# A change to a kernel

A Trainium2 kernel in raw Bass. Each change is traced through the code before it is run; then its result is given, and at the end why.

## The inputs

From the reference program:

~~~python
kernel_name = 'mk_gnn_ffn_d2_gnn_r16_6e0166'
~~~

The reference program's inputs, by name, type and shape:

~~~text
x: float32 [6250, 256]
src: int32 [100000]
dst: int32 [100000]
edge_attr_64: float32 [100000, 64]
edge_weight: float32 [100000]
L0_gnn_w_self: float32 [256, 256]
L0_gnn_w_neigh: float32 [256, 256]
L0_ffn_sW1: float32 [256, 256]
L0_ffn_sb1: float32 [256]
L0_ffn_sW2: float32 [256, 128]
L0_ffn_sb2: float32 [128]
L0_ffn_sW3: float32 [128, 256]
L0_ffn_sb3: float32 [256]
L0_ffn_eW1: float32 [4, 256, 128]
L0_ffn_eb1: float32 [4, 128]
L0_ffn_eW2: float32 [4, 128, 64]
L0_ffn_eb2: float32 [4, 64]
L0_ffn_eW3: float32 [4, 64, 256]
L0_ffn_eb3: float32 [4, 256]
L0_ffn_gW: float32 [256, 4]
L0_ffn_gb: float32 [4]
L1_gnn_u: float32 [64, 128]
L1_gnn_W1: float32 [448, 512]
L1_gnn_b1: float32 [512]
L1_gnn_W2: float32 [512, 256]
L1_gnn_b2: float32 [256]
L1_ffn_Wg: float32 [8, 256]
L1_ffn_bg: float32 [8]
L1_ffn_W1: float32 [8, 1024, 256]
L1_ffn_b1: float32 [8, 1024]
L1_ffn_W2: float32 [8, 256, 1024]
L1_ffn_b2: float32 [8, 256]
~~~

## The kernel

This version passes the check below. Parts that the changes do not touch are left out, as marked.

~~~python
import concourse.bass as bass
from concourse import mybir
from contextlib import ExitStack
import itertools
import math
P = 128
D = 256
N = 6250
NT = -(-N // P)
NP = NT * P
G = 7
NG = NT // G
E = 100000
RUN = 4
NC = -(-E // (P * RUN)) * RUN
EP = NC * P
PAD_KEY = NP
NB = NT + 1
RUNS = NC // RUN
SLOTS = 7
ITS = RUNS // SLOTS
assert ITS * SLOTS == RUNS
QC = 112
QJ = NC // QC
COL_PARTS = ((0, 4), (4, QJ))
IDX_PARTS = (0, 3, SLOTS)
HALF_B = 25
X_PARTS = ((0, 1), (1, 3), (3, NG))
assert QC * QJ == NC
STEP4 = 16
HALF4 = 4
NI4 = -(-(-(-E // (P * RUN)) + NT - 1) // STEP4) * STEP4
IJ = -(-NI4 // P)
AHEAD = 4
COUNT_ITS = 7
FIRST = 96
RANKS = 4
UNTIL = 200
# ... lines 39 to 44 stand in the diff
assert NRANK >= NT + 1
EA = 64
ER = EA + 2
RING = 8
assert NC + P <= 2 * 512
NX = 8
HX = 1024
W = 2 * P
NWIDE = -(-(2 * NP - NX * (W - 1)) // W)
NBLK = (2 * NP - NWIDE * W + NX * (P - 1)) // P
NBLK += NBLK % 2
NTAB = NWIDE + 2 + NBLK + 2
SPARE = NBLK + 2 - (2 * NP - NWIDE * W) // P
assert NWIDE % 2 == 0 and SPARE * P >= 2 * W and W == D
CAP = NP + P
ED = D + 1 + NX
assert NG % 2 == 1
# ... lines 62 to 68 left out
ds = bass.ds
class Chain:
    def __init__(self, engine, sem, base=0):
        self.engine, self.sem, self.base, self.n = engine, sem, base, 0
    def add(self, instruction):
        self.n += 1
        instruction.then_inc(self.sem, 1)
    def sync(self):
        self.engine.wait_ge(self.sem, self.base + self.n)
def wide(v, n):
    return v[:, :].unsqueeze(2).to_broadcast([P, G, n])
# ... lines 80 to 82 left out
assert sum(PAIRS, ()) == sum(FOURS, ()) == tuple(range(G))
XN_PARTS = (range(0, 4), range(4, G))
assert NB % 5 == 0
HALVES = ((0, 4 * P), (4 * P, G * P))
SC = 28
# ... lines 88 to 90 left out
SPENT = tuple(tuple(sum(1 for b in range((h + 1) * SC // EACH) if b % TURNS == turn) for turn in range(TURNS)) for h in range(2))
QUARTERS = NC // SC // NG
assert QUARTERS == 4 and QUARTERS * SC * NG == NC and 4 * SC // EACH == 28
assert NC % (2 * SC) == 0 and SC % EACH == 0 and 2 * SC % (TURNS * EACH) == 0
H5_BASE, A5_BASE, T5_BASE = NG * 4, NG * 2, NG * 2
def build(nc, a, out):
    ctx = ExitStack()
    def sb(name, shape, dt=f32, scope=None):
        return (scope or ctx).enter_context(nc.sbuf_tensor(name, shape, dt))
    def sem(name):
        return ctx.enter_context(nc.semaphore(name))
    def dram(name, shape, dt=f32):
        return nc.dram_tensor(name, shape, dt, kind="Internal").ap()
    with ctx:
        xn_d = dram("xn_rows", [NP, D])
        edges_d = dram("sorted_edges", [EP, ER])
        item_d = dram("item_rows", [2, NI4 + P], i32)
        xd_d = dram("dispatched", [NX * CAP + SPARE * P, ED])
        hx_d = dram("hidden_parts", [NG * P, 4 * G * P])
        psum = ctx.enter_context(nc.psum_tensor("psum", [P, 8, 512], f32))
        ident = sb("ident", [P, P])
        iota_r = sb("iota_r", [P, P])
        upper = sb("upper", [P, P])
        ones = sb("ones", [P, P])
        xr = sb("xr", [P, NT, D])
        rstd = sb("rstd", [P, NT])
        nmr = sb("nmr", [P, NT])
        sd = sb("sd", [P, G])
        eps = sb("eps", [P, 1])
        early = ctx.enter_context(ExitStack())
        pos_i = sb("pos_i", [P, NC], i32, early)
        acc = sb("acc", [P, NB, D], f32, early)
        s_const = sem("constants")
        s_x = [sem(f"x_loaded{g}") for g in range(len(X_PARTS))]
        s_dst = sem("dst_loaded")
# ... lines 126 to 146 left out
        def alone(engine):
            engine.sem_inc(s_turn, 1)
        def normalise(dve, own, x, g, ln, s_var, s_sd, s_rstd):
            nc.vector.memset(ln["nil"][:, 2:3], 0.0)
            for k in range(G):
                last = nc.vector.bn_stats(ln["stats"][:, k, :], x[:, ds(g * G + k, 1), :].squeeze(1))
# ... lines 153 to 165 left out
        def banks(first, width):
            return psum[:, first:first + -(-width // 512), :].rearrange("p b n -> p (b n)")[:, 0:width]
        def top_two(own, gt, g1, rev, n):
            for v, o, eq, sc, key, src in (("v1", "o1", "eq", "sc", "k1", "g"), ("v2", "o2", "eq2", "sc2", "k2", "g2")):
# ... lines 170 to 176 left out
                own.add(nc.vector.tensor_tensor(gt[sc][:, :, :], gt[eq][:, :, :], rev[:, 0:n].unsqueeze(1).to_broadcast([P, G, n]), ALU.mult))
# ... lines 178 to 189 left out
        with ExitStack() as ph:
            it_src = sb("it_src", [P, NC], i32, ph)
            dst_c = sb("dst_c", [P, NC], f32, ph)
            w_c = sb("w_c", [P, NC], f32, ph)
            rows = sb("rows", [P, SLOTS * RUN, D], f32, ph)
            shared = sb("shared", [P, 5 * QJ * P], f32, ph)
            hot = shared[:, 0:RING * RUN * P].rearrange("p (u c n) -> p u c n", u=RING, c=RUN)
            raw_f = shared[0:QC, 0:3 * QJ * P].rearrange("p (n j e) -> p n j e", n=3, j=QJ)
            raw_i = shared[0:QC, 3 * QJ * P:5 * QJ * P].bitcast(i32).rearrange("p (n j e) -> p n j e", n=2, j=QJ)
            idx = sb("idx", [P, SLOTS * RUN], i32, ph)
            tile_b0 = sb("tile_b0", [P, NI4 + AHEAD], f32, ph)
            row_i = sb("row_i", [1, 4, NI4 + AHEAD], i32, ph)
            row4_i = sb("row4_i", [1, 2, NI4 + P], i32, ph)
            iota_i = sb("iota_i", [P, P], i32, ph)
            dst_i = sb("dst_i", [P, NC], i32, ph)
            src_i = sb("src_i", [P, NC], i32, ph)
            dst_f = sb("dst_f", [P, NC], f32, ph)
            src_f = sb("src_f", [P, NC], f32, ph)
            junk = sb("junk", [P, NC], f32, ph)
            junk2 = sb("junk2", [P, NC], f32, ph)
# ... lines 210 to 225 left out
            ddif = sb("ddif", [P, NT], f32, ph)
            geq = sb("geq", [P, IJ, NT], f32, ph)
            prod = sb("prod", [P, IJ, NT], f32, ph)
# ... lines 229 to 239 left out
            kb = sb("kb", [P, NC], f32, ph)
            halves = [j[:, :].bitcast(bf16).rearrange("p (h c) -> p h c", h=2) for j in (junk, junk2)]
            kept = psum[:, RING - 2:RING, :].rearrange("p b n -> p (b n)")
            mask, iota_p = kept[:, 0:NC], kept[:, NC:NC + P]
            rank, pos = dst_f, sb("pos", [P, NC], f32, ph)
            def bank(u):
                return u if u < RING - 2 else u - AHEAD
            def evicted(u):
                return u + 1 + AHEAD if bank(u) in (RING - 2 - AHEAD, RING - 1 - AHEAD) else u + 1
# ... lines 249 to 257 left out
            with nc.Block() as block:
                @block.sync
                def _(sp):
# ... lines 261 to 268 left out
                    for g in range(NG):
                        for h, tiles in enumerate(XN_PARTS):
                            sp.wait_ge(s_xn, g * G + tiles[-1] + 1)
                            first = (g * G + tiles[0]) * P
                            sp.dma_start(xn_d[first:first + len(tiles) * P, :].rearrange("(t p) d -> p t d", p=P),
                                         xn_st[:, tiles[0]:tiles[-1] + 1, :]).then_inc(s_xst[h], 16)
                    sp.sem_inc(s_free0, SLOTS)
                    sp.wait_ge(s_row, 1)
                    with sp.Fori(0, ITS) as it:
                        for u in range(SLOTS):
                            done = sp.value_load(row_i[0:1, 3, ds(it * SLOTS + u, 1)], min_val=1, max_val=NI4 + RING)
                            sp.wait_ge(s_mm, done)
                            sp.sem_inc(s_free0, 1)
                    sp.wait_ge(s_row, 2)
                    sp.dma_start(item_d.unsqueeze(0), row4_i[:, :, :]).then_inc(s_rst, 16)
                    sp.wait_ge(s_rst, 16)
                @block.gpsimd
                def _(pool):
                    own = Chain(pool, s_const)
                    own.add(pool.memset(ident[:, :], 0.0))
                    own.add(pool.memset(ones[:, :], 1.0))
# ... lines 290 to 296 left out
                    own.add(pool.affine_select(out=ident[:, :], in_=ident[:, :], compare_op=ALU.not_equal,
                                               fill=1.0, base=0, pattern=[[-1, P]], channel_multiplier=1))
                    own.add(pool.affine_select(out=upper[:, :], in_=ones[:, :], compare_op=ALU.is_gt,
# ... lines 300 to 303 left out
                    with pool.Fori(0, ITS) as it:
                        for u in range(SLOTS):
# ... lines 306 to 310 left out
                            for c in range(u * RUN, (u + 1) * RUN):
# ... lines 312 to 315 left out
                def _(act):
                    act.wait_ge(s_own, 2)
                    act.wait_ge(s_const, 7)
                    act.dma_start(xd_d[NX * CAP:NX * CAP + SPARE * P, :].rearrange("(r p) d -> p r d", p=P),
                                  zero[:, :].unsqueeze(1).to_broadcast([P, SPARE, ED])).then_inc(s_xdz, 16)
# ... lines 321 to 324 left out
                    def normalised(g):
                        act.wait_ge(s_ln, g + 1)
                        for h, tiles in enumerate(XN_PARTS):
                            if g > 0:
                                act.wait_ge(s_xst[h], 16 * g)
                            for k in tiles:
# ... lines 331 to 339 left out
                    def indices(part, first):
                        c0, c1 = IDX_PARTS[part] * RUN, IDX_PARTS[part + 1] * RUN
                        nc.scalar.activation(idx[:, c0:c1], it_src[:, ds(first + c0, c1 - c0)], ACT.Copy).then_inc(s_idx, 1)
# ... lines 343 to 357 left out
                    def weigh(it, u):
                        act.wait_ge(s_const, 1)
                        act.wait_ge(s_gat[u], it * (16 * RUN) + 16 * RUN)
                        for c in range(RUN):
                            row = rows[:, u * RUN + c, :]
                            last = nc.scalar.activation(row, row, ACT.Copy, scale=w_c[:, ds((it * SLOTS + u) * RUN + c, 1)])
                        last.then_inc(s_got, 1)
                    with act.Fori(0, COUNT_ITS) as it:
                        for u in range(SLOTS):
                            weigh(it, u)
                            if u + 1 in IDX_PARTS:
                                indices(IDX_PARTS.index(u + 1) - 1, (it + 1) * (SLOTS * RUN))
                            source_count(it * SLOTS + u + 1)
                    with act.Fori(COUNT_ITS, ITS - 1) as it:
                        for u in range(SLOTS):
                            weigh(it, u)
                            if u + 1 in IDX_PARTS:
                                indices(IDX_PARTS.index(u + 1) - 1, (it + 1) * (SLOTS * RUN))
# ... lines 376 to 379 left out
                def _(dve):
                    own = Chain(dve, s_own)
                    dve.sem_inc(s_acc, RING)
# ... lines 383 to 392 left out
                    own.add(nc.vector.memset(row_i[:, :, NI4:NI4 + AHEAD], 1))
                    own.add(nc.vector.memset(row4_i[:, :, NI4:NI4 + P], 0))
                    own.add(nc.vector.memset(tile_b0[:, NI4:NI4 + AHEAD], 0.0))
# ... lines 396 to 401 left out
                    dve.sem_inc(s_sgn, 1)
                    def columns(n, to):
                        for h, (j0, j1) in enumerate(COL_PARTS):
                            dve.wait_ge(s_et, 2 * n + h + 1)
                            here = psum[:, 2 * n + h, 0:(j1 - j0) * QC]
                            if n == 0:
                                last = nc.vector.tensor_scalar(to[:, j0 * QC:j1 * QC], here, float(NP - 1), None, ALU.min)
                            else:
                                last = nc.vector.tensor_copy(to[:, j0 * QC:j1 * QC], here)
                            last.then_inc(s_ec, 1)
                    for g in range(NG):
# ... lines 413 to 422 left out
                        dve.sem_inc(s_var, 1)
# ... lines 424 to 442 left out
                    def item_tables(runs_per_item):
# ... lines 444 to 458 left out
                        own.add(nc.vector.tensor_tensor(geq[:, :, :], iend[:, 0:NT].unsqueeze(1).to_broadcast([P, IJ, NT]),
                                                        item_f[:, :].unsqueeze(2).to_broadcast([P, IJ, NT]), ALU.is_le))
# ... lines 461 to 464 left out
                        own.add(nc.vector.tensor_tensor(ddif[:, :], dif[:, 1:NB], dif[:, 0:NT], ALU.subtract))
                        own.sync()
                        own.add(nc.vector.tensor_tensor(prod[:, :, :], geq[:, :, :],
                                                        ddif[:, :].unsqueeze(1).to_broadcast([P, IJ, NT]), ALU.mult))
# ... lines 469 to 473 left out
                        own.add(nc.vector.tensor_scalar(tab[:, 1, :], tab[:, 1, :], float(RUNS - 1), None, ALU.min))
# ... lines 475 to 477 left out
                    own.add(nc.vector.tensor_scalar(upper_half, upper_half, float(NC), 0.5, ALU.add, ALU.mult))
                    own.sync()
                    dve.sem_inc(s_cum, 1)
# ... lines 481 to 483 left out
                    item_tables(P * RUN)
                    own.add(nc.vector.tensor_scalar(sev_i[:, :], tab[:, 1, :], 9363.0, None, ALU.mult))
                    own.add(nc.vector.tensor_tensor(upto[:, :, :], item_f[:, :].unsqueeze(2).to_broadcast([P, IJ, NB]),
# ... lines 487 to 500 left out
                    dve.sem_inc(s_tab, 1)
# ... lines 502 to 506 left out
                    dve.sem_inc(s_row, 1)
# ... lines 508 to 512 left out
                    def table(row, at):
                        return nc.values_load_multi_w_load_instructions(
                            row_i[0:1, row, ds(at, AHEAD)], [mybir.EngineType.DVE], min_val=row, max_val=NB - 1 if row == 0 else RUNS,
                            skip_runtime_bounds_check_because="tiles and runs are clamped to the last")[1]
                    def onehots(i, u, run):
                        dve.wait_ge(s_mm, i + 1)
                        nc.vector.scalar_tensor_tensor(
                            hot[:, u, :, :], iota_p.unsqueeze(1).to_broadcast([P, RUN, P]), tile_b0[:, ds(i, 1)],
                            dst_c[:, ds((run - 1) * RUN, RUN)].unsqueeze(2).to_broadcast([P, RUN, P]), ALU.add, ALU.is_equal).then_inc(s_hot, 1)
                    def products(first, half):
                        tiles = table(0, first + half * AHEAD)
                        runs = table(1, first + half * AHEAD + AHEAD)
                        for k in range(AHEAD):
                            u = half * AHEAD + k
                            onehots(first + u + AHEAD, (u + AHEAD) % RING, runs[k])
                            dve.wait_ge(s_mm, first + u + RING + 1)
                            dve.wait_ge(s_acc, first + u + RING)
                            there = acc[:, ds(tiles[k], 1), :].squeeze(1)
                            nc.vector.tensor_tensor(there, there, psum[:, bank(u), 0:D], ALU.add).then_inc(s_acc, 1)
                    runs = table(1, 0)
# ... lines 533 to 537 left out
                    dve.wait_ge(s_acc, RING + FIRST)
# ... lines 539 to 543 left out
                    dve.sem_inc(s_cum, 1)
# ... lines 545 to 551 left out
                    dve.sem_inc(s_tab, 1)
# ... lines 553 to 555 left out
                    dve.sem_inc(s_row, 1)
                    dve.sem_inc(s_rank, 1)
# ... lines 558 to 580 left out
                def _(pe):
                    pe.sem_inc(s_mm, RING)
# ... lines 583 to 595 left out
                    nc.tensor.matmul(psum[:, 6, 0:NB + 1], ones[:, :], cum[:, 0, :], start=True, stop=True).then_inc(s_off, 1)
                    pe.wait_ge(s_ec, 6)
                    def in_rows(bank, kinds):
                        for n, k in enumerate(kinds):
                            for j in range(IJ):
                                at = (n * IJ + j) * P
# ... lines 602 to 609 left out
                    def products(it):
                        for half in range(2):
                            at = it * RING + half * AHEAD
                            slots = nc.values_load_multi_w_load_instructions(
                                row_i[0:1, 2, ds(at, AHEAD)], [mybir.EngineType.PE], min_val=0, max_val=(SLOTS - 1) * RUN,
                                skip_runtime_bounds_check_because="a slot is a run's number modulo SLOTS")[1]
                            for k in range(AHEAD):
                                u = half * AHEAD + k
                                pe.wait_ge(s_hot, it * RING + u + 1)
                                pe.wait_ge(s_acc, it * RING + evicted(u))
                                run = pe.value_load(row_i[0:1, 1, ds(at + k, 1)], min_val=1, max_val=RUNS)
                                pe.wait_ge(s_got, run)
                                for c in range(RUN):
                                    last = nc.tensor.matmul(psum[:, bank(u), 0:D], hot[:, u, c, :], rows[:, ds(slots[k] + c, 1), :].squeeze(1),
                                                            start=c == 0, stop=c == RUN - 1)
                                last.then_inc(s_mm, 1)
# ... lines 626 to 644 left out
        with ExitStack() as ph3:
# ... lines 646 to 710 left out
            with nc.Block() as block:
                @block.sync
                def _(sp):
# ... lines 714 to 716 left out
                    for dst, src in (
# ... lines 718 to 726 left out
                        (b3[4:5, :], a["sb3"].unsqueeze(0)),
                        (gw[:, :, :], a["gW"].rearrange("(c p) n -> p c n", p=P)),
                        (gb[:, :], a["gb"].unsqueeze(0)),
                        (b1[:, 0:2], a["sb1"].rearrange("(m p) -> p m", p=P)),
                        (b1[:, 2:6], a["eb1"].rearrange("e p -> p e")),
                        (b2[:, 0:1], a["sb2"].unsqueeze(1)),
# ... lines 733 to 738 left out
                    with sp.Fori(0, NC // SC // 2 - 1) as it:
# ... lines 740 to 744 left out
                def _(pool):
# ... lines 746 to 756 left out
                    def behind_dense(g, first, k):
                        if k in (0, 2) and not first:
# ... lines 759 to 780 left out
                    def scatter(g, first):
                        for q in range(QUARTERS):
# ... lines 783 to 785 left out
                            at = ds(g * (QUARTERS * SC) + q * SC, SC)
                            pool.tensor_copy(sidx[:, h, :], pos_i[:, at]).then_inc(s_side, 1)
                            pool.wait_ge(s_side, g * QUARTERS + q + 1)
                            alone(pool)
                            for c in range(SC):
                                batch = (q * SC + c) // EACH
                                turn = batch % TURNS
                                if c % EACH == 0:
                                    behind_dense(g, first, batch)
                                    if not (first and batch < TURNS):
                                        pool.wait_ge(s_sca[turn], (g * (QUARTERS // 2 * PER_TURN) + batch // TURNS) * (16 * EACH))
                                        alone(pool)
                                pool.indirect_dma_start(
                                    out=edges_d, out_offset=bass.IndirectOffsetOnAxis(ap=sidx[:, h, c:c + 1], axis=0),
                                    in_=stage[:, h, c, :], in_offset=None).then_inc(s_sca[turn], 16)
                    scatter(0, True)
                    with pool.Fori(1, NG) as g:
                        scatter(g, False)
                    for turn in range(TURNS):
                        pool.wait_ge(s_sca[turn], 16 * EACH * PER_TURN * (NC // SC // 2))
                @block.scalar
                def _(act):
                    act.wait_ge(s_w3, 16 * 18)
                    act.wait_ge(s_c3, 7)
                    act.sem_inc(s_t2, 1)
                    act.sem_inc(s_hx, 1)
                    with act.Fori(0, NG) as g:
                        act.wait_ge(s_const, 1)
                        act.wait_ge(s_t2, g * 2 + 1)
                        for j, ks in enumerate(PAIRS):
                            for k in ks:
                                t = g * G + k
                                nc.scalar.activation(xs[:, k, 0:D], xr[:, ds(t, 1), :].squeeze(1), ACT.Identity,
                                                     bias=nmr[:, ds(t, 1)], scale=rstd[:, ds(t, 1)])
                                last = nc.scalar.activation(xs[:, k, D:2 * D], acc[:, ds(t, 1), :].squeeze(1), ACT.Copy)
# ... lines 821 to 833 left out
                        for ks in FOURS:
                            for k in ks:
                                last = nc.scalar.activation(xs[:, k, 0:D], xr[:, ds(g * G + k, 1), :].squeeze(1), ACT.Identity,
# ... lines 837 to 853 left out
                        for ks in FOURS:
                            for k in ks:
                                last = nc.scalar.activation(xs[:, k, 0:D], xr[:, ds(g * G + k, 1), :].squeeze(1), ACT.Identity,
# ... lines 857 to 865 left out
                def _(pe):
                    pe.wait_ge(s_w3, 16 * 18)
                    pe.wait_ge(s_c3, 7)
                    pe.sem_inc(s_x2, 1)
                    pe.sem_inc(s_hc5, 1)
                    with pe.Fori(0, NG) as g:
                        def transposes(j):
# ... lines 873 to 875 left out
                            for k in PAIRS[j]:
                                for c in range(4):
                                    last = nc.tensor.transpose(psum[:, 4 + k % 4, c * P:(c + 1) * P], xs[:, k, c * P:(c + 1) * P], ident[:, :])
                            last.then_inc(s_t1, 1)
                        def products(j):
                            pe.wait_ge(s_t1c, g * 4 + j + 1)
                            for k in PAIRS[j]:
                                for c in range(4):
                                    w = (w_self if c < 2 else w_neigh)[:, c % 2, :]
                                    last = nc.tensor.matmul(psum[:, k // 2, k % 2 * D:(k % 2 + 1) * D], tT[:, k % 4, c, :], w,
                                                            start=c == 0, stop=c == 3)
                            last.then_inc(s_gnn, 1)
# ... lines 888 to 896 left out
                        products(0)
                        transposes(2)
                        products(1)
                        transposes(3)
                        products(2)
                        products(3)
                        for r, ks in enumerate(FOURS):
                            pe.wait_ge(s_y, g * 2 + r + 1)
                            for k in ks:
                                for c in range(2):
                                    at = k % 2 * D + c * P
                                    last = nc.tensor.transpose(psum[:, 4 + k // 2, at:at + P], xs[:, k, c * P:(c + 1) * P], ident[:, :])
# ... lines 909 to 914 left out
                        def logits(ks):
                            for k in ks:
# ... lines 917 to 919 left out
                                last = nc.tensor.matmul(psum[:, 0, k * 4:k * 4 + 4], ones[0:1, :], gb[:, :], start=False, stop=True)
# ... lines 921 to 940 left out
                        for n, (c0, c1) in enumerate(HALVES):
                            for k in range(c0 // P, c1 // P):
                                last = nc.tensor.transpose(psum[0:5, n, k * P - c0:(k + 1) * P - c0], cf[:, k, :], ident[:, :])
# ... lines 944 to 951 left out
                        for ks in FOURS:
                            for k in ks:
                                there = psum[:, 4 + k // 2, k % 2 * D:(k % 2 + 1) * D]
                                for m in range(3):
                                    nc.tensor.matmul(there, h2[:, m, k * P:(k + 1) * P], w3[:, m, :], start=m == 0, stop=False)
                                last = nc.tensor.matmul(there, cfT[:, k * P:(k + 1) * P], b3[:, :], start=False, stop=True)
                            last.then_inc(s_y3, 1)
                        for r, ks in enumerate(FOURS):
                            pe.wait_ge(s_a5, g * 2 + r + 1)
                            for k in ks:
                                for c in range(2):
                                    at = k % 2 * D + c * P
                                    last = nc.tensor.transpose(psum[:, k // 2, at:at + P], xs[:, k, c * P:(c + 1) * P], ident[:, :])
# ... lines 965 to 971 left out
                def _(dve):
                    dve.wait_ge(s_c3, 7)
                    nc.vector.tensor_copy(rev[:, :], rev_i[:, :]).then_inc(s_own3, 1)
                    with dve.Fori(0, NG) as g:
                        own = Chain(dve, s_own3, 1 + g * DENSE0_OWN)
                        def turned(bank, ks):
                            here = banks(bank + ks[0] // 2, len(ks) * D).rearrange("p (k c n) -> p c k n", c=2, n=P)
                            there = yT[:, :, ks[0] * P:(ks[-1] + 1) * P].rearrange("p c (k n) -> p c k n", n=P)
                            return nc.vector.tensor_copy(there, here)
# ... lines 981 to 992 left out
                        for k in range(G):
                            x = xr[:, ds(g * G + k, 1), :].squeeze(1)
# ... lines 995 to 1037 left out
                        assert own.n == DENSE0_OWN, own.n
# ... lines 1039 to 1048 left out
        s_free = sem("moe_dispatch_done")
        s_pad = sem("moe_filled")
        s_sum = sem("rows_stored_out")
        s_dp = [sem(f"moe_slot_moved{k}") for k in range(G)]
        with ExitStack() as ph4:
            sums = sb("sums", [P, NB, P], f32, ph4)
            aggT = sums[0:EA + 1, :, :]
            rcount = sb("rcount", [P, NB], f32, ph4)
            s_own4 = sem("later_vector_own")
            s_one = sem("l1_onehot_ready")
            s_prd = sem("l1_products")
            s_add = sem("l1_added")
            s_row4 = [sem(f"l1_rows_loaded{u}") for u in range(STEP4)]
            s_deg = sem("l1_degrees_in_psum")
            with ExitStack() as ph5:
                items4 = sb("items4", [2, NI4 + P], i32, ph5)
                tile_bi = sb("tile_bi", [P, NI4 + P], i32, ph5)
# ... lines 1066 to 1078 stand in the diff
                                    skip_runtime_bounds_check_because="a run's number is clamped to the last")[1]
                                for k in range(RING):
                                    u = half * RING + k
# ... lines 1082 to 1105 stand in the diff
                        own = Chain(dve, s_own4)
                        own.add(nc.vector.memset(aggT[:, :, :], 0.0))
                        dve.wait_ge(s_rst, 48)
                        own.add(nc.vector.tensor_scalar(tile_b[:, :], tile_bi[:, :], float(P), None, ALU.mult))
                        own.sync()
                        def onehots(it, u):
                            dve.wait_ge(s_row4[u], it * 16 + 16)
                            dve.wait_ge(s_prd, STEP4 - RING + it * STEP4 + u + 1)
                            nc.vector.scalar_tensor_tensor(
                                hot4[:, u % RING, :, :], iota_r[:, :].unsqueeze(1).to_broadcast([P, RUN, P]), tile_b[:, ds(it * STEP4 + u, 1)],
# ... lines 1116 to 1138 stand in the diff
                gw1e = sb("gw1e", [EA, 4, P], f32, ph6)
                u0 = sb("u0", [P, 1], f32, ph6)
                gb1 = sb("gb1", [P, 4], f32, ph6)
                hbias = sb("hbias", [P, 4], f32, ph6)
                gw2 = sb("gw2", [P, 4, D], f32, ph6)
                gb2 = sb("gb2", [P, D], f32, ph6)
                fg = sb("fg", [P, 2, NX], f32, ph6)
                fbg = sb("fbg", [P, NX], f32, ph6)
                rev5 = sb("rev5", [P, NX], f32, ph6)
                rev5_i = sb("rev5_i", [P, NX], i32, ph6)
                spread = sb("spread", [P, G, P], f32, ph6)
                xs6 = sb("xs6", [P, 3, G, ED], f32, ph6)
                token = sb("token", [P, NT], i32, ph6)
                hx5 = sb("hx5", [P, 4, G * P], f32, ph6)
# ... lines 1153 to 1169 left out
                def part(whole, first, *shape):
                    n = math.prod(shape)
                    names = "abc"[:len(shape)]
                    return whole[:, first:first + n].rearrange(f"p ({' '.join(names)}) -> p {' '.join(names)}",
# ... lines 1174 to 1183 left out
                pad_i, nb_i, nb_s = (part(flat, first, NX).bitcast(i32) for first in itertools.islice(after, 3))
# ... lines 1185 to 1220 left out
                NARROW = NWIDE + 2
                LAST = NX * CAP + (SPARE - 1) * P
# ... lines 1223 to 1238 left out
                with nc.Block() as block:
                    @block.sync
                    def _(sp):
                        with nc.allow_non_contiguous_dma(reason="a few hundred biases"):
                            for dst, src in (
                                (gw1e[:, :, :], a["g_W1"][D:D + EA, :].rearrange("p (m n) -> p m n", n=P)),
                                (gw1u, a["g_W1"][D + EA:D + EA + P, :].rearrange("p (m n) -> p m n", n=P)),
                                (u0[:, :], a["g_u"][0, :].unsqueeze(1)),
# ... lines 1247 to 1256 left out
                        with nc.allow_non_contiguous_dma(reason="the experts' biases by hidden unit"):
# ... lines 1258 to 1263 left out
                        sp.wait_ge(s_x3, NT)
                        sp.dma_start(out["y"][(NT - G) * P:NP, :].rearrange("(t p) d -> p t d", p=P), xr[:, NT - G:NT, :]).then_inc(s_sum, 16)
# ... lines 1266 to 1268 left out
                        sp.wait_ge(s_y6, NT)
                        sp.wait_ge(s_tab, 3)
                        def expert(j):
                            return sp.value_load(etab[0:1, ds(j, 1)], min_val=0, max_val=NX - 1)
                        def weights_of(e, u, signal):
                            sp.dma_start(wide_w[:, u, :, :], a["f_W1"][ds(e, 1), :, :].squeeze(0).rearrange("(c p) n -> p c n", p=P)).then_inc(signal, 16)
                        def load_wide(j, u):
                            first = sp.value_load(rtab[0:1, ds(j, 1)], min_val=0, max_val=LAST - P)
                            sp.dma_start(wide_x[:, u, :, :], xd_d[ds(first, W), :].rearrange("(p h) d -> p h d", h=2)).then_inc(s_in[u], 16)
                        for u in range(2):
                            weights_of(expert(u), u, s_in[u])
                        sp.wait_ge(s_free, NG)
                        for u in range(2):
                            load_wide(u, u)
                        with sp.Fori(0, NWIDE // 2 - 1) as it:
# ... lines 1284 to 1290 left out
                        def load_narrow(j, u):
                            first = sp.value_load(rtab[0:1, ds(j + NARROW, 1)], min_val=0, max_val=LAST)
                            sp.dma_start(xb[:, u, :], xd_d[ds(first, P), :]).then_inc(s_in[u], 16)
                        for u in range(2):
                            sp.wait_ge(s_in[u], 16 * NWIDE)
                            sp.sem_inc(s_in[u], 32)
# ... lines 1297 to 1300 left out
                        with sp.Fori(0, NBLK // 2) as it:
# ... lines 1302 to 1313 left out
                    def _(pool):
                        pool.iota(rev5_i[:, :], pattern=[[-1, NX]], base=NX, channel_multiplier=0).then_inc(s_c5, 1)
                        pool.iota(run_i[:, :], pattern=[[CAP, NX]], base=-1, channel_multiplier=0).then_inc(s_c5, 1)
                        pool.iota(token[:, :], pattern=[[P, NT]], base=0, channel_multiplier=1).then_inc(s_c5, 1)
# ... lines 1318 to 1320 left out
                        def bias(g):
                            x = xr[:, ds(g * G, G), :]
                            pool.tensor_tensor(x, x, gb2[:, :].unsqueeze(1).to_broadcast([P, G, D]), ALU.add).then_inc(s_c5, 1)
                        pool.wait_ge(s_w3, 16 * (18 + 8))
                        for g in range(NG):
                            bias(g)
                        def dispatch(g):
                            pool.wait_ge(s_pl7, g + 1)
                            for k in range(G):
                                for n in range(2):
                                    pool.indirect_dma_start(
                                        out=xd_d, out_offset=bass.IndirectOffsetOnAxis(ap=id6[:, g % 3, n, k:k + 1], axis=0),
                                        in_=xs6[:, g % 3, k, :], in_offset=None).then_inc(s_dp[k], 16)
                        def dispatched(g):
                            for k in range(G):
                                pool.wait_ge(s_dp[k], g * 32 + 32)
# ... lines 1337 to 1343 stand in the diff
                        pool.wait_ge(s_n7, NG + 2)
                        pool.wait_ge(s_pl7, NG + 1)
# ... lines 1346 to 1352 stand in the diff
                            alone(pool)
                            pool.tensor_copy(wide_meta[:, u, :, :], wide_early[:, u, :, :]).then_inc(s_meta, 1)
                        wide_tokens(0, 0)
                        with pool.Fori(0, NWIDE // 2) as it:
                            for u in range(2):
                                j = it * 2 + u
                                wide_tokens(j + 1, 1 - u)
                                for h in range(2):
                                    pool.wait_ge(s_yw, j * 2 + h + 1)
                                    alone(pool)
                                    pool.indirect_dma_start(
                                        out=out["y"], out_offset=bass.IndirectOffsetOnAxis(ap=wide_meta[:, u, h, 0:1].bitcast(i32), axis=0),
                                        in_=wide_y[:, u, h, :], in_offset=None, compute_op=ALU.add).then_inc(s_yo, 16)
                                pool.wait_ge(s_yo, (j + 1) * 32)
# ... lines 1367 to 1372 left out
                        with pool.Fori(0, NBLK // 2) as it:
# ... lines 1374 to 1383 left out
                    def _(act):
# ... lines 1385 to 1388 left out
                        def node_rows(g):
                            for k in range(G):
                                t = g * G + k
                                last = nc.scalar.activation(spread[:, k, :], ident[:, :], ACT.Copy, scale=rcount[:, ds(t, 1)])
# ... lines 1393 to 1399 left out
                        def gate_rows(g):
                            act.wait_ge(s_ln6, g + 1)
                            if g >= 3:
                                act.wait_ge(s_free, g - 2)
                            for k in range(G):
                                nc.scalar.activation(xs6[:, g % 3, k, 0:D], xr[:, ds(g * G + k, 1), :].squeeze(1), ACT.Identity,
# ... lines 1406 to 1438 left out
                        act.sem_inc(s_yb, 1)
                        with act.Fori(0, NWIDE // 2) as it:
                            for u in range(2):
                                j = it * 2 + u
                                e = act.value_load(etab[0:1, ds(j, 1)], min_val=0, max_val=NX - 1)
# ... lines 1444 to 1459 left out
                        with act.Fori(0, NBLK // 2) as it:
                            for u in range(2):
                                j = it * 2 + u
                                e = act.value_load(etab[0:1, ds(j + NARROW, 1)], min_val=0, max_val=NX - 1)
# ... lines 1464 to 1476 left out
                    def _(pe):
# ... lines 1478 to 1481 left out
                        def reciprocals(g):
                            pe.wait_ge(s_a5, A5_BASE + g + 1)
                            for n, (c0, c1) in enumerate(HALVES):
                                nc.tensor.matmul(psum[0:EA, n, 0:c1 - c0], ones[:, 0:EA], spread[:, c0 // P:c1 // P, :].rearrange("p k n -> p (k n)"),
                                                 start=True, stop=True).then_inc(s_t5, 1)
                        def hidden(g):
                            pe.wait_ge(s_tc5, T5_BASE + g * 2 + 2)
                            pe.wait_ge(s_x3, g * G)
                            for q in range(8):
# ... lines 1491 to 1493 left out
                                mean = aggT[0:EA, ds(g * G + c0 // P, (c1 - c0) // P), :].rearrange("p k n -> p (k n)")
                                nc.tensor.matmul(psum[:, 4 + q % 4, 0:c1 - c0], gw1e[:, m, :], mean, start=True, stop=True).then_inc(s_h5, 1)
                        def counts(g):
                            pe.wait_ge(s_n7, g + 1)
                            nc.tensor.matmul(psum[:, 3, 0:NX], ones[:, :], cnt6[:, :], start=True, stop=True)
# ... lines 1499 to 1509 left out
                        def turn(g, k):
# ... lines 1511 to 1513 left out
                            for c in range(2):
                                last = nc.tensor.transpose(psum[:, k % 2, c * P:(c + 1) * P], xs6[:, g % 3, k, c * P:(c + 1) * P], ident[:, :])
# ... lines 1516 to 1555 left out
                        def expert(j):
                            return pe.value_load(etab[0:1, ds(j, 1)], min_val=0, max_val=NX - 1)
                        def wide_transpose(j, u, n):
# ... lines 1559 to 1561 left out
                            for c in range(2):
                                for h in range(2):
                                    last = nc.tensor.transpose(psum[:, 0, c * W + h * P:c * W + (h + 1) * P],
                                                               wide_x[:, u, h, c * P:(c + 1) * P], ident[:, :])
# ... lines 1566 to 1568 left out
                        with pe.Fori(0, NWIDE // 2) as it:
                            for u in range(2):
# ... lines 1571 to 1580 left out
                                for h in range(2):
                                    for m in range(M):
# ... lines 1583 to 1586 left out
                                        last = nc.tensor.matmul(psum[:, 5 + h, 0:D], wide_hT[:, m, h * P:(h + 1) * P],
                                                                fw2[:, ds(e, 1), m, :].squeeze(1), start=m == 0, stop=m == M - 1)
                                    last.then_inc(s_m2, 1)
                        def transpose_x(j, u, n):
                            pe.wait_ge(s_in[u], n + LOADED)
                            pe.wait_ge(s_xc, j + TURNED)
                            for c in range(2):
                                last = nc.tensor.transpose(psum[:, 0, c * P:(c + 1) * P], xb[:, u, c * P:(c + 1) * P], ident[:, :])
# ... lines 1595 to 1606 left out
                        with pe.Fori(0, NBLK // 2) as it:
                            for u in range(2):
# ... lines 1609 to 1611 left out
                                for m in range(M):
                                    last = nc.tensor.transpose(psum[:, 3 + m // 4, m % 4 * P:(m % 4 + 1) * P], hs[:, m * P:(m + 1) * P], ident[:, :])
# ... lines 1614 to 1621 left out
                                for m in range(M):
                                    last = nc.tensor.matmul(psum[:, 5, 0:D], hT[:, m, :], fw2[:, ds(now, 1), m, :].squeeze(1), start=m == 0, stop=m == M - 1)
                                last.then_inc(s_m2, 1)
                    @block.vector
                    def _(dve):
# ... lines 1627 to 1633 left out
                        def node_columns(g):
                            for n, (c0, c1) in enumerate(HALVES):
                                dve.wait_ge(s_t5, T5_BASE + g * 2 + n + 1)
                                mean = aggT[0:EA, ds(g * G + c0 // P, (c1 - c0) // P), :]
                                nc.vector.tensor_tensor(mean, mean, psum[0:EA, n, 0:c1 - c0].rearrange("p (k n) -> p k n", n=P), ALU.mult).then_inc(s_tc5, 1)
# ... lines 1639 to 1644 left out
                        def statistics(g, k):
                            dve.wait_ge(s_x3, g * G + k + 1)
                            last = nc.vector.bn_stats(ln6["stats"][:, k, :], xr[:, ds(g * G + k, 1), :].squeeze(1))
                            if k == G - 1:
                                own.add(last)
                        def node_sums(g, ks):
                            dve.wait_ge(s_c5, g + 7)
                            for k in ks:
                                dve.wait_ge(s_o5, g * G + k + 1)
                                x = xr[:, ds(g * G + k, 1), :].squeeze(1)
# ... lines 1655 to 1669 left out
                        def gates(g):
                            dve.wait_ge(s_lg6, g + 1)
                            nc.vector.tensor_tensor(gt5["g"][:, :, :], psum[:, 2, 0:NX * G].rearrange("p (k e) -> p k e", e=NX),
                                                    fbg[:, :].unsqueeze(1).to_broadcast([P, G, NX]), ALU.add).then_inc(s_gl6, 1)
# ... lines 1674 to 1685 left out
                        def places(g):
# ... lines 1687 to 1693 left out
                            for n, of in enumerate(("o1", "o2")):
                                own.add(nc.vector.tensor_tensor(sel6[:, n, :, :], gt5[of][:, :, :], pos6[:, :, :], ALU.mult))
# ... lines 1696 to 1722 left out
                        own = Chain(dve, s_own4, 4)
# ... lines 1724 to 1778 left out
                        dve.sem_inc(s_tab, 1)
# ... lines 1780 to 1815 left out
                        with dve.Fori(0, NBLK // 2) as it:
                            for u in range(2):
# ... lines 1818 to 1828 left out
                                nc.vector.tensor_tensor(yb[:, u, :], psum[:, 5, 0:D], fb2[:, ds(e, 1), :].squeeze(1), ALU.add).then_inc(s_yb, 1)
# ... lines 1830 to 1864 left out
~~~

## The check

Each version is built for the chip and then run in the instruction-level simulator with its race detector on. The run must end, and the outputs must be finite and agree with the reference within bounds. A version can fail by a data race, a semaphore race, a deadlock, NaN or inf, wrong values, a read of memory that it has not written, or a refusal by the build. The simulator fills memory that was never written with NaN and refuses most reads of bytes that still belong to an earlier tile. The race detector takes semaphore waits and drains, with what follows from them, as order. Queue order serves between TensorE's matmuls and transposes, except in the row-tile case below; on another engine it does not order a compute instruction's write after an earlier compute instruction's read, whatever the distance. It also counts as data races, when nothing orders them, two engines on one PSUM bank and 32-partition quadrant, reads included; two matmuls from different row tiles of one tiling mode into one bank and quadrant; and two Pool instructions in which different Q7 cores both read or both write the same 16 partitions, the cores being counted from each operand's start partition. A wait on an engine's compute instruction covers its earlier compute instructions. Most reads of SBUF or PSUM bytes last written under another tensor's name are refused, padding included.

## Change 1, to the kernel above

~~~diff
--- before.py
+++ after.py
@@ -39,6 +39,8 @@
 NI_A = 248
 assert NI_A % 8 == 0 and FIRST % 8 == 0 and UNTIL % 8 == 0
 assert RUNS + NT - 1 <= NI_A <= NI4
+ITS4 = (RUNS + NT - 1) // STEP4
+assert ITS4 * STEP4 + HALF4 == RUNS + NT - 1
 assert COUNT_ITS * SLOTS + 1 == NT + 1
 assert COUNT_ITS * SLOTS + NT + 1 - SLOTS <= FIRST
 NRANK = RANKS * (UNTIL - FIRST) // 8
@@ -1066,13 +1068,15 @@
                 tile_b = sb("tile_b", [P, NI4 + P], f32, ph5)
                 rows4 = sb("rows4", [P, STEP4, RUN, ER], f32, ph5)
                 hot4 = sb("hot4", [P, RING, RUN, P], f32, ph5)
+                degrees = sb("degrees", [NB, P], f32, ph5)
+                s_deg_in = sem("l1_degrees_moved")
                 with nc.Block() as block:
                     @block.sync
                     def _(sp):
                         sp.dma_start(tile_bi[:, :], item_d[0:1, :].partition_broadcast(P).squeeze(1)).then_inc(s_rst, 16)
                         sp.dma_start(items4[:, :], item_d).then_inc(s_rst, 16)
                         sp.wait_ge(s_rst, 48)
-                        with sp.Fori(0, NI4 // STEP4) as it:
+                        with sp.Fori(0, ITS4) as it:
                             for half in range(2):
                                 runs = nc.values_load_multi_w_load_instructions(
                                     items4[1:2, ds(it * STEP4 + half * RING, RING)], [mybir.EngineType.SP], min_val=0, max_val=NC // RUN - 1,
@@ -1082,24 +1086,33 @@
                                     sp.wait_ge(s_prd, it * STEP4 + u + 1)
                                     sp.dma_start(rows4[:, u, :, :], edges_d[ds(runs[k] * (P * RUN), P * RUN), :].rearrange(
                                         "(p c) f -> p c f", c=RUN)).then_inc(s_row4[u], 16)
+                        runs = nc.values_load_multi_w_load_instructions(
+                            items4[1:2, ITS4 * STEP4:ITS4 * STEP4 + HALF4], [mybir.EngineType.SP], min_val=0, max_val=NC // RUN - 1,
+                            skip_runtime_bounds_check_because="a run's number is clamped to the last")[1]
                         for u in range(HALF4):
-                            sp.wait_ge(s_prd, NI4 + u + 1)
-                            sp.dma_start(rows4[:, u, :, :], edges_d[EP - P * RUN:EP, :].rearrange("(p c) f -> p c f", c=RUN)).then_inc(s_row4[u], 16)
+                            sp.wait_ge(s_prd, ITS4 * STEP4 + u + 1)
+                            sp.dma_start(rows4[:, u, :, :], edges_d[ds(runs[u] * (P * RUN), P * RUN), :].rearrange(
+                                "(p c) f -> p c f", c=RUN)).then_inc(s_row4[u], 16)
+                        sp.wait_ge(s_add, RING + ITS4 * STEP4 + HALF4)
+                        sp.dma_start(degrees[:, :], aggT[EA:EA + 1, :, :].squeeze(0)).then_inc(s_deg_in, 16)
+                        sp.wait_ge(s_deg_in, 16)
                     @block.tensor
                     def _(pe):
                         pe.sem_inc(s_prd, STEP4)
-                        with pe.Fori(0, NI4 // STEP4) as it:
+                        def products(it, u):
+                            pe.wait_ge(s_one, it * STEP4 + u + 1)
+                            pe.wait_ge(s_add, it * STEP4 + u + 1)
+                            for c in range(RUN):
+                                last = nc.tensor.matmul(psum[0:EA + 1, u % RING, 0:P], rows4[:, u, c, 0:EA + 1], hot4[:, u % RING, c, :],
+                                                        start=c == 0, stop=c == RUN - 1)
+                            last.then_inc(s_prd, 1)
+                        with pe.Fori(0, ITS4) as it:
                             for u in range(STEP4):
-                                pe.wait_ge(s_one, it * STEP4 + u + 1)
-                                pe.wait_ge(s_add, it * STEP4 + u + 1)
-                                for c in range(RUN):
-                                    last = nc.tensor.matmul(psum[0:EA + 1, u % RING, 0:P], rows4[:, u, c, 0:EA + 1], hot4[:, u % RING, c, :],
-                                                            start=c == 0, stop=c == RUN - 1)
-                                last.then_inc(s_prd, 1)
-                        pe.wait_ge(s_add, RING + NI4)
-                        for b in range(NB):
-                            last = nc.tensor.matmul(psum[:, 0, b:b + 1], aggT[EA:EA + 1, b, :], ones[EA:EA + 1, 0:1], start=True, stop=True)
-                        last.then_inc(s_deg, 1)
+                                products(it, u)
+                        for u in range(HALF4):
+                            products(ITS4, u)
+                        pe.wait_ge(s_deg_in, 16)
+                        nc.tensor.transpose(psum[:, HALF4, 0:NB], degrees[:, :], ident[0:NB, 0:NB]).then_inc(s_deg, 1)
                     @block.vector
                     def _(dve):
                         dve.sem_inc(s_add, RING)
@@ -1116,23 +1129,30 @@
                                 rows4[:, u, :, EA + 1:EA + 2].bitcast(i32).to_broadcast([P, RUN, P]), ALU.add, ALU.is_equal).then_inc(s_one, 1)
                         for u in range(HALF4):
                             onehots(0, u)
-                        with dve.Fori(0, NI4 // STEP4) as it:
+                        def add(it, u, tile):
+                            dve.wait_ge(s_prd, STEP4 + it * STEP4 + u + 1)
+                            dve.wait_ge(s_add, RING + it * STEP4 + u)
+                            there = aggT[:, ds(tile, 1), :].squeeze(1)
+                            nc.vector.tensor_tensor(there, there, psum[0:EA + 1, u % RING, 0:P], ALU.add).then_inc(s_add, 1)
+                        def tiles_of(first):
+                            return nc.values_load_multi_w_load_instructions(
+                                items4[0:1, ds(first, HALF4)], [mybir.EngineType.DVE], min_val=0, max_val=NB - 1,
+                                skip_runtime_bounds_check_because="a tile's number is a count of at most NB - 1 buckets")[1]
+                        with dve.Fori(0, ITS4) as it:
                             for quarter in range(4):
-                                tiles = nc.values_load_multi_w_load_instructions(
-                                    items4[0:1, ds(it * STEP4 + quarter * HALF4, HALF4)], [mybir.EngineType.DVE], min_val=0, max_val=NB - 1,
-                                    skip_runtime_bounds_check_because="a tile's number is a count of at most NB - 1 buckets")[1]
+                                tiles = tiles_of(it * STEP4 + quarter * HALF4)
                                 for k in range(HALF4):
                                     u = quarter * HALF4 + k
                                     if quarter < 3:
                                         onehots(it, u + HALF4)
                                     else:
                                         onehots(it + 1, k)
-                                    dve.wait_ge(s_prd, STEP4 + it * STEP4 + u + 1)
-                                    dve.wait_ge(s_add, RING + it * STEP4 + u)
-                                    there = aggT[:, ds(tiles[k], 1), :].squeeze(1)
-                                    nc.vector.tensor_tensor(there, there, psum[0:EA + 1, u % RING, 0:P], ALU.add).then_inc(s_add, 1)
+                                    add(it, u, tiles[k])
+                        tiles = tiles_of(ITS4 * STEP4)
+                        for u in range(HALF4):
+                            add(ITS4, u, tiles[u])
                         dve.wait_ge(s_deg, 1)
-                        nc.vector.tensor_scalar(rcount[:, :], psum[:, 0, 0:NB], 1.0, None, ALU.max).then_inc(s_own4, 1)
+                        nc.vector.tensor_scalar(rcount[:, :], psum[:, HALF4, 0:NB], 1.0, None, ALU.max).then_inc(s_own4, 1)
                         dve.wait_ge(s_own4, own.n + 1)
                         nc.vector.reciprocal(rcount[:, :], rcount[:, :]).then_inc(s_own4, 1)
             with ExitStack() as ph6:
@@ -1337,7 +1357,8 @@
                             pool.sem_inc(s_free, 1)
                         for g in range(NG - 1):
                             dispatch(g)
-                            dispatched(g)
+                            if g < NG - 3:
+                                dispatched(g)
                         dispatch(NG - 1)
                         pool.iota(zero8[:, D:D + 1].bitcast(i32), pattern=[[0, 1]], base=NP, channel_multiplier=1).then_inc(s_c5, 1)
                         pool.wait_ge(s_c5, NG + 7)
@@ -1346,7 +1367,8 @@
                         for e in range(NX):
                             pool.indirect_dma_start(out=xd_d, out_offset=bass.IndirectOffsetOnAxis(ap=pad_i[:, e:e + 1], axis=0),
                                                     in_=zero8, in_offset=None).then_inc(s_pad, 16)
-                        dispatched(NG - 1)
+                        for g in range(NG - 3, NG):
+                            dispatched(g)
                         pool.wait_ge(s_sum, 16 * NG)
                         def wide_tokens(j, u):
                             pool.wait_ge(s_xc, j + 1)
~~~

### Trace

1. The hunks in order.
 - Constants: `ITS4` and an assert.
 - Allocations: `degrees` [NB, P] in SBUF and the semaphore `s_deg_in`.
 - SP: loop to `ITS4`, a tail of 4 row loads with run numbers from `items4`, then a DMA of `aggT` row 64 into `degrees`.
 - PE: `products(it, u)`, a tail of 4, then one transpose into PSUM bank 4 in place of 50 matmuls into bank 0.
 - DVE: `add`, `tiles_of`, a tail of 4, `rcount` read from bank 4.
 - Pool: `dispatched(g)` in the loop only for g < NG - 3; `dispatched(4)`, `(5)`, `(6)` after the pad scatters. It touches `s_dp[k]`, `s_free`, `xs6`, `id6`, `xd_d`.

2. Constants. NT = 49, NC = 784, RUNS = 196, NB = 50, NI4 = 256. RUNS + NT - 1 = 244, ITS4 = 15, and 15*16 + 4 = 244, so the assert holds. Are 244 items enough? There are 196 runs and 48 boundaries between 49 real tiles, so at most 244 pairs. A pair of the pad bucket may be left out, but it only feeds tile 49, which is no node tile. The clipped items were surplus.

3. SP row loads. In the loop at it = 0, slot u waits `s_prd` >= u + 1, met by the PE's initial 16. At it = 7 it waits 113 + u, which is 16 plus items up to 96 + u. In the tail `sp.wait_ge(s_prd, ITS4 * STEP4 + u + 1)` is 241 + u, which is 16 plus items 0 to 224 + u, so slot u has been consumed. Slots 0 to 3 get 16 loads each, a total of 256 on `s_row4[u]`; slots 4 to 15 get 15. The tail's run numbers come from columns 240 to 243, inside `items4`, which `s_rst` >= 48 covers.

4. DVE one-hots. Four are made first, then 240 in the loop; at it = 14, quarter 3 calls `onehots(15, k)`. It waits `s_row4[k]` >= 256, which the tail load supplies, and `s_prd` >= 16 - 8 + 240 + k + 1 = 249 + k. That is 16 plus items to 232 + k, the last user of hot slot k. Could the tail load depend on that one-hot? It depends only on products to 224 + k, so no cycle appears. `s_one` ends at 244.

5. PE tail. `products(15, u)` waits `s_one` >= 241 + u and `s_add` >= 241 + u. With 8 initial, the latter means the add of item 232 + u, the last reader of bank u, is done. The first trip (1 + u) and a middle one (it = 7, 113 + u) follow the same formula. The DVE tail waits `s_prd` >= 257 + u, the product's own increment, and `s_add` >= 248 + u, its preceding add. All counts match.

6. Degree move. SP waits `s_add` >= 8 + 240 + 4 = 252, exactly the last add, so row 64 is final. The DMA increments `s_deg_in` once by 16, and PE waits 16. `degrees` is written in full, 50 partitions by 128, before the transpose reads it under the same name. The output [128, 50] in bank 4 is fp32, and the identity is [50, 50]. Bank 4's last add was item 236, earlier than `s_add` = 252, so the wait on the DMA carries that order. `s_deg` then guards the DVE read.

7. Is the source operand `aggT[EA:EA + 1, :, :].squeeze(0)` legal? The squeeze drops the one-partition dimension, leaving a leading dimension of 50 with a step of 128 elements, all within partition 64. The Trainium skill on DMA says the DGE takes the partition from dim 0, and warns against later dims that step partitions; here no later dim does. What the builder makes of a leading step that is not a row is not settled by any printed line. This stays a moderate risk, and no failure is established from it.

8. `s_own4`. The memset and the scale make 2, the max makes 3 and the reciprocal 4. The wait `own.n + 1` = 3 holds, and the later `Chain(dve, s_own4, 4)` matches. The new tensor adds 512 bytes per partition.

9. Pool dispatch. Each `dispatch(g)` issues, for every k, two indirect DMAs with `.then_inc(s_dp[k], 16)`. `dispatched(g)` waits `s_dp[k]` >= `g * 32 + 32`. Before, in the loop, group g's wait came directly after its issue, so the semaphore's maximum at that moment was the awaited value itself. For g = 0 the pair 32/32 still holds, and for g = 3 the pair 128/128.

10. Slot reuse. `gate_rows(g)` waits `s_free` >= g - 2. For g = 6 that is 4, given by `dispatched(0)` to `(3)`, all still in the loop. `dispatch(4)`, `(5)` and `(6)` therefore receive their inputs and no cycle forms. The printed guard for the `xs6` slots survives.

11. The late waits. After `dispatched(3)`, `s_dp[0]` is 128. Then dispatches 4, 5 and 6 issue six DMAs on it with no completion wait on `s_dp` between them; `s_pl7` says only that the inputs of the next group are ready. Those inputs need just four frees, by step 10, so nothing printed holds group 5 until group 4 has landed. The semaphore can climb to 224.

12. `dispatched(4)` then waits `s_dp[0]` >= 160. Could something other than group 4's two DMAs meet it? The remaining 32 can come from group 5's pair, from group 6's, or from a mixture of per-engine increments. The Trainium skill on DMA states that two DMAs in flight on one semaphore can fill one another's count, and that issue on the same queue gives no completion order. The same holds for 192 in `dispatched(5)`; only 224 in `dispatched(6)` is unambiguous. The fact that `dispatched(6)` later covers the data does not make the wait at 160 unambiguous.

13. Does a line close it? The intervening waits are `s_c5`, `s_n7` and `s_pl7`, which count compute, not these DMAs. The pad scatters use `s_pad`. Nothing printed orders group 4's increments before those of groups 5 and 6. The final data order for SP's `s_free` >= NG is sound, since it needs `dispatched(6)`, so wrong values are unlikely.

14. Weighing. The l1 shortening closes on its counts. The squeezed DMA source is an open risk at the build. The strongest finding is the pair of late waits at 160 and 192 on `s_dp[k]` with increments in flight up to 224, present on every schedule as an unordered count. The forecast is a semaphore race at the first of these waits.

Verdict before the run: it fails with a semaphore race (chance of passing: 22 in 100).

### Result

The version was refused by the build.

~~~text
ValueError: I-5660: neuron-cc cannot compile the DMA traced at kernel.py:1097. Its source access pattern on sums is [[128, 50], [1, 128]] ([step, count] in elements, after Bass reshaped it to match the other side), starting at element 409600. Dim 0 has a step of 128, but dim 0 on SB visits partitions, which are 6400 elements apart in this tensor. To stay inside one partition, make that partition dim 0 with a count of 1 and put the steps in later dims, for example tile[p : p + 1, :].rearrange("o (a b) -> o a b", b=...). To visit several partitions, step a multiple of 6400 elements, or issue one DMA for each step of dim 0.
  line 1885, in kernel: r = _run(nc, [laid], core_ids=[0])
~~~

## Trying a fix

Step 7 of the trace left this operand open, and the build refuses it. `aggT[EA:EA + 1, :, :].squeeze(0)` drops the partition dimension, so dim 0 of the source on `sums` becomes [128, 50]. Partitions are 6400 elements apart, and the start 409600 is 64 * 6400. A repair has to keep partition 64 as dim 0 on the source and still spread NB rows over partitions. A DRAM tensor between does both, in the forms already printed for `item_d`.

~~~diff
--- before.py
+++ after.py
@@ -1070,4 +1070,5 @@
                 hot4 = sb("hot4", [P, RING, RUN, P], f32, ph5)
                 degrees = sb("degrees", [NB, P], f32, ph5)
+                degrees_d = dram("degree_rows", [NB, P])
                 s_deg_in = sem("l1_degrees_moved")
                 with nc.Block() as block:
@@ -1095,6 +1096,8 @@
                                 "(p c) f -> p c f", c=RUN)).then_inc(s_row4[u], 16)
                         sp.wait_ge(s_add, RING + ITS4 * STEP4 + HALF4)
-                        sp.dma_start(degrees[:, :], aggT[EA:EA + 1, :, :].squeeze(0)).then_inc(s_deg_in, 16)
+                        sp.dma_start(degrees_d.unsqueeze(0), aggT[EA:EA + 1, :, :]).then_inc(s_deg_in, 16)
                         sp.wait_ge(s_deg_in, 16)
+                        sp.dma_start(degrees[:, :], degrees_d).then_inc(s_deg_in, 16)
+                        sp.wait_ge(s_deg_in, 32)
                     @block.tensor
                     def _(pe):
@@ -1112,5 +1115,5 @@
                         for u in range(HALF4):
                             products(ITS4, u)
-                        pe.wait_ge(s_deg_in, 16)
+                        pe.wait_ge(s_deg_in, 32)
                         nc.tensor.transpose(psum[:, HALF4, 0:NB], degrees[:, :], ident[0:NB, 0:NB]).then_inc(s_deg, 1)
                     @block.vector
~~~

The store keeps one partition as dim 0, as the store of `row4_i` does, and the load has the form of the one into `items4`. SP waits for 16 before it loads, and the PE waits for both at 32, so no increment is left uncounted. The refusal should go. It may have hidden the fault of steps 12 and 13: `dispatched(4)` waits for 160 on `s_dp[k]` while groups 5 and 6 may count too. That weighs heavily. Chance of passing: 24 in 100.

The patched version failed with a semaphore race.

~~~text
SemaphoreRace: Pool (I-7061) waits for semaphore $194 moe_slot_moved0 >= 160, which can be met by Pool (I-6903) (incremented it to 144), Pool (I-6906) (incremented it to 160) and also by Pool (I-6989) (incremented it to 208), Pool (I-6992) (incremented it to 224): on hardware the wait may pass after either.
~~~

### A second try, on top of the first

The refusal is gone, and the fault that it hid, found in steps 11 to 13, now shows. `moe_slot_moved0` is `s_dp[0]`. The wait for 160 is the one of `dispatched(4)`: 4 * 32 + 32. Group 4's two DMAs bring 144 and 160, and group 6's bring 208 and 224. All are issued before that wait, and nothing orders the later increments after the earlier ones. The change set this off by moving the waits of groups 4 and 5 behind `dispatch(NG - 1)`; the wait of `dispatched(5)` for 192 has the same slip. One repair is to wait only for a count that takes in all that is in flight, which is 7 * 32 = 224, and still raise `s_free` to NG. Restoring each group's wait in the loop would undo the overlap.

~~~diff
--- before.py
+++ after.py
@@ -1371,6 +1371,6 @@
                             pool.indirect_dma_start(out=xd_d, out_offset=bass.IndirectOffsetOnAxis(ap=pad_i[:, e:e + 1], axis=0),
                                                     in_=zero8, in_offset=None).then_inc(s_pad, 16)
-                        for g in range(NG - 3, NG):
-                            dispatched(g)
+                        dispatched(NG - 1)
+                        pool.sem_inc(s_free, 2)
                         pool.wait_ge(s_sum, 16 * NG)
                         def wide_tokens(j, u):
~~~

On each `s_dp[k]` the wait for 128 in `dispatched(3)` comes before groups 4 to 6 are issued, and the wait for 224 counts every increment, so neither is ambiguous. `s_free` goes 4, 5, 7, and SP's wait for NG is met only after all the dispatches landed. `gate_rows` needs at most 4, so no cycle forms. What remains is a fault in left-out lines that leaned on the earlier waits. Chance of passing: 84 in 100.

The patched version passed the check.

The last run confirms both tries at once, by check only, since the patched version was not run on a chip. It cures the race: the wait for 224 counts every increment on its semaphore. In the printed lines no wait asks for 5 or 6 on `s_free`, so no data there hung on the two ambiguous waits. The overlap of groups 4 to 6 stays; the frees of groups 4 and 5 now come with group 6's. The first try's "no increment is left uncounted" is false of SP's wait for 16: the load's increment is uncounted, but safe, being ordered after that wait.

## Why change 1 failed

On SBUF, dim 0 of an operand alone selects partitions; the message applies this, and the Trainium skill's page on DMA gives it. The matmuls that the change replaced read `aggT` at partition `EA` without a DMA.

Of DMAs in flight on one semaphore, an increment that a wait for at least a count leaves out is safe only if ordered after the wait or after the counted increments. `dispatched(g)` right behind `dispatch(g)` put group g + 1's after the wait.

The trace in hindsight. Step 7 went wrong. It formed the right question and the right pattern, "a leading dimension of 50 with a step of 128 elements", then said "here no later dim does" and left it as "a moderate risk". It tested the rule's clause on later dims and not its first half. The printed `sums` shape gives the row length to hold against that step, which would have shown the refusal before any run.

Step 14 then ranked a simulator race above a build-time question, though a refusal is met first.

Steps 11 to 13 hold: the race that they name appeared as soon as the build accepted the DMA, at the wait that step 14 forecast. The counts of steps 2 to 5 hold on recounting.

To carry over. When a DMA moves one partition's row of an SBUF tensor across several partitions, write out the source as [step, count] after each `squeeze` and compare dim 0's step with the tensor's elements per partition. A squeezed partition dim leaves a free-dim step in dim 0, which the build refuses.
